# A change to a kernel

A Trainium2 kernel in raw Bass. Each change is traced through the code before it is run; then its result is given, and at the end why.

## The inputs

From the reference program:

~~~python
kernel_name = 'mk_conv_seq_d2_conv_nchw96_r2_b770cd'
~~~

The reference program's inputs, by name, type and shape:

~~~text
x: float32 [4, 48, 128, 128]
L0_conv_norm1_g: float32 [48]
L0_conv_norm1_b: float32 [48]
L0_conv_qkv_w: float32 [144, 48]
L0_conv_qkv_b: float32 [144]
L0_conv_rpb_table: float32 [225, 4]
L0_conv_proj_w: float32 [48, 48]
L0_conv_proj_b: float32 [48]
L0_conv_norm2_g: float32 [48]
L0_conv_norm2_b: float32 [48]
L0_conv_fc1_w: float32 [192, 48]
L0_conv_fc1_b: float32 [192]
L0_conv_fc2_w: float32 [48, 192]
L0_conv_fc2_b: float32 [48]
L0_conv_rel_idx: int32 [64, 64]
L1_conv_w1: float32 [288, 48]
L1_conv_g1: float32 [288]
L1_conv_b1: float32 [288]
L1_conv_m1: float32 [288]
L1_conv_v1: float32 [288]
L1_conv_wd: float32 [288, 1, 3, 3]
L1_conv_gd: float32 [288]
L1_conv_bd: float32 [288]
L1_conv_md: float32 [288]
L1_conv_vd: float32 [288]
L1_conv_w2: float32 [48, 288]
L1_conv_g2: float32 [48]
L1_conv_b2: float32 [48]
L1_conv_m2: float32 [48]
L1_conv_v2: float32 [48]
~~~

## The kernel

This version passes the check below. Parts that the changes do not touch are left out, as marked.

~~~python
from contextlib import ExitStack
import numpy as np
import concourse.bass as bass
from concourse import mybir
F32 = mybir.dt.float32
I32 = mybir.dt.int32
ALU = mybir.AluOpType
ACT = mybir.ActivationFunctionType
AX_X = mybir.AxisListType.X
P = 128
B, C, H, W = 4, 48, 128, 128
WS, NH = 8, 4
HD = C // NH
NT = WS * WS
EPS = 1e-5
ONE = 64
LN_AT, X_AT = (0, ONE), (ONE, 0)
GW = 64
PAIRS = GW // (2 * WS)
TOK = PAIRS * 2 * NT
GROUPS = B * (H // WS) * (W // GW)
VE = HD + 1
MID = 112
HID0 = 4 * C
HID1 = 288
PH, PW = 8, 8
PIN, POUT = (PH + 2) * (PW + 2), PH * PW
PC, PR = 8, 16
PATCHES = PC * PR
MROWS = 112
HALF = PC * PW
SC = HALF + 2
CH = 96
CHUNKS = HID1 // CH
TCH = 32
LOADS = CH // TCH
HALVES = B * 2
STRIPS = GROUPS // 2
EXPANDS = PATCHES // 4
DUNIT = 16
DEPTHS = CH // DUNIT
# ... lines 42 to 44 left out
def bc(ap, axis, n):
    a = ap.unsqueeze(axis)
    shape = list(a.shape)
    shape[axis] = n
    return a.broadcast_to(shape)
def find_bias(nc, d, block, scratch, psum, before_lookups):
    ctx = ExitStack()
    sb = lambda n, s, t=F32: ctx.enter_context(nc.sbuf_tensor(n, s, t))
    sem = lambda n: ctx.enter_context(nc.semaphore(n))
# ... lines 54 to 59 left out
        sem(n) for n in ("t_cleared", "ids_loaded", "table_loaded", "ids_cast", "hot", "looked_up"))
# ... lines 61 to 65 left out
        for dst, src in ((ids[:, :], d["rel_idx"].partition_broadcast(P)), (number[:, :], d["number"])):
            sp.dma_start(dst, src).then_inc(ids_loaded, 16)
        sp.wait_ge(cleared, 1)
        for t, rows in ((0, slice(0, P)), (1, slice(P, d["table"].shape[0]))):
# ... lines 70 to 90 left out
def attention(nc, d):
    with ExitStack() as ctx:
        sb = lambda n, s, t=F32: ctx.enter_context(nc.sbuf_tensor(n, s, t))
        sem = lambda n: ctx.enter_context(nc.semaphore(n))
        ident = sb("ident", [P, P])
        eps = sb("eps", [P, 1])
        w_qk, w_v, w_o = sb("w_qk", [P, 112]), sb("w_v", [P, 2 * C]), sb("w_o", [P, 2 * C])
# ... lines 98 to 116 left out
        on = sb("on", [P, PAIRS, ONE])
        oT = sb("oT", [P, TOK // 2])
        mid = [sb(f"mid{s}", [P, PAIRS, MID]) for s in range(2)]
        psum = ctx.enter_context(nc.psum_tensor("psum1", [P, 8, 512], F32))
# ... lines 121 to 124 left out
        ps_xT, ps_v, ps_y = ps_a[:, 0:TOK // 2], ps_a[:, 0:PAIRS * C], ps_a[:, TOK // 2:TOK // 2 + PAIRS * C]
        ps_o, ps_oT = ps_b[:, 0:PAIRS * NH * VE], ps_b[:, TOK // 2:TOK]
        w_loaded, fixed, w_bias, w_ready = sem("w_loaded"), sem("fixed"), sem("w_bias"), sem("w_ready")
        ident_put, lnrow_put, row_put, rows_loaded = sem("ident_put"), sem("lnrow_put"), sem("row_put"), sem("rows_loaded")
        x_loaded = [sem(f"x_loaded{s}") for s in range(2)]
        bias_put = sem("bias_put")
        stored = [sem(f"mid_stored{s}") for s in range(2)]
# ... lines 132 to 134 left out
        xnT_ready, xnT_copied, qk_ready, q_copied, k_copied = (
            sem(n) for n in ("xnT_ready", "xnT_copied", "qk_ready", "q_copied", "k_copied"))
        v_ready, v_copied, s_ready, top_done, sub_done, exp_done = (
            sem(n) for n in ("v_ready", "v_copied", "s_ready", "top_done", "sub_done", "exp_done"))
        pT_ready, pT_copied, o_ready, rden_done, on_done, oT_ready, oT_copied, y_ready, res_done = (
# ... lines 140 to 151 left out
        def halves(t):
            return t.rearrange("q (a e t) -> q e a t", e=2, t=P)
# ... lines 154 to 161 stand in the diff
                step(i + 1, 1)
            for i in range(GROUPS - 6, GROUPS + 3):
                step(i, i % 2)
        block = ctx.enter_context(nc.Block(name="attention"))
        def shift_rows(pe):
            pe.wait_ge(w_loaded, 16 * W_LOADS)
# ... lines 168 to 170 left out
        def put_bias(eng, write, half):
            eng.wait_ge(looked_up, 1)
            eng.wait_ge(fixed, FIXED)
            cols = slice(NT // 2 * half, NT // 2 * half + NT // 2)
            found = psum[NT * half:NT * half + NT, half, 0:NH * NT // 2].rearrange("q (h m) -> q h m", h=NH)
            for s in range(2):
                write(kb[s][0:NT, :, :, cols], bc(found, 1, 2 * PAIRS)).then_inc(bias_put, 1)
# ... lines 178 to 190 left out
        def _(act):
            act.wait_ge(fixed, W_FIXED)
            for dst, src in ((ident[:, :], d["ident"]), (qkv_w[0:C, :], d["qkv_wT"]), (qkv_w[ONE:ONE + C, :], d["qkv_wT"]),
# ... lines 194 to 197 left out
                act.dma_start(dst, src).then_inc(w_loaded, 16)
            for g in range(2):
                load_x(act, g, g)
            act.wait_ge(row_put, 2)
            for e in range(2):
# ... lines 203 to 209 stand in the diff
            dve.wait_ge(fixed, W_FIXED + 3)
            dve.wait_ge(w_loaded, 16 * W_LOADS)
            for s in range(2):
                last = nc.vector.tensor_copy(qa[s][0:NT, :].rearrange("q (n t) -> q n t", n=2 * PAIRS),
                                             bc(ident[0:NT, 0:NT], 1, 2 * PAIRS))
            last.then_inc(ident_put, 1)
            for e in range(2):
# ... lines 217 to 219 left out
                nc.vector.tensor_scalar(w_qk[r, ONE:ONE + C], qkv_w[r, C:2 * C], ln_g[r, 0:1], None, ALU.mult)\
                    .then_inc(w_ready, 1)
                nc.vector.tensor_scalar(w_v[r, C * e:C * e + C], qkv_w[r, 2 * C:3 * C], ln_g[r, 0:1], None, ALU.mult)\
                    .then_inc(w_ready, 1)
            dve.wait_ge(w_bias, 1)
            nc.vector.tensor_tensor(lnrow[:, :], ps_a[0:1, 0:3 * C], qkv_b[:, :], ALU.add).then_inc(lnrow_put, 1)
# ... lines 226 to 232 stand in the diff
                if has(i - 3):
                    sp.wait_ge(mid_done, i - 2)
                    sp.dma_start(d["tok_mid"][i - 3], mid[1 - s][:, :, :]).then_inc(stored[1 - s], 16)
                if has(i + 2):
                    sp.wait_ge(k_copied, i + 3)
# ... lines 238 to 245 left out
            for s in range(2):
                sp.wait_ge(stored[s], 16 * (GROUPS // 2))
        @block.tensor
        def _(pe):
            pe.wait_ge(w_ready, 6)
# ... lines 251 to 257 stand in the diff
                        at = 256 * (p % 2) + P * h
                        mm = nc.tensor.transpose(ps_p[:, k, at:at + P], prob[1 - s][:, NH * p + 2 * h:NH * p + 2 * h + 2, :],
                                                 ident[:, :])
                mm.then_inc(pT_ready, 1)
            def step(i, s):
                if has(i):
# ... lines 264 to 266 left out
                    for n in range(2 * PAIRS):
                        p, w = divmod(n, 2)
# ... lines 269 to 274 stand in the diff
                        pe.wait_ge(v_copied, i + 1)
                    for a in range(PAIRS // 2):
                        mm = nc.tensor.transpose(ps_xT[:, P * a:P * a + P], xn[s][:, 2 * a:2 * a + 2, :], ident[:, :])
                    mm.then_inc(xnT_ready, 1)
                if has(i - 1):
# ... lines 280 to 292 stand in the diff
                    wait(pe, k_copied, i + 2)
                    for a in range(PAIRS // 2):
                        for e in range(2):
                            r = slice(ONE * e, ONE * e + ONE)
                            mm = nc.tensor.matmul(ps_k[0:112, e, P * a:P * a + P], w_qk[r, :], xnT[s][r, P * a:P * a + P],
                                                  start=True, stop=True)
# ... lines 299 to 310 stand in the diff
                    for p in range(PAIRS):
                        for h in range(2):
                            for w in range(2):
                                at = 2 * VE * (2 * p + h)
                                mm = nc.tensor.matmul(ps_o[NT * w:NT * w + NT, at:at + 2 * VE], probT[:, p, h, NT * w:NT * w + NT],
                                                      vb[1 - s][:, p, h, w, :], start=True, stop=True)
                    mm.then_inc(o_ready, 1)
                if has(i + 1):
                    wait(pe, res_done, i - 1)
                    for a in range(PAIRS // 2):
# ... lines 321 to 327 stand in the diff
                if has(i - 2):
                    dve.wait_ge(o_ready, i - 1)
                    o = ps_o.rearrange("q (p h e) -> q p h e", h=NH, e=VE)
                    nc.vector.reciprocal(rden[:, :].rearrange("q (p h) -> q p h", h=NH), o[:, :, :, HD]).then_inc(rden_done, 1)
# ... lines 332 to 364 left out
                if has(i + 2):
                    dve.wait_ge(qk_ready, i + 3)
                    nc.vector.tensor_copy(halves(qa[s][ONE:ONE + C, :]), ps_k[0:C, :, :].rearrange("q e (a t) -> q e a t", t=P))\
                        .then_inc(q_copied, 1)
                if has(i - 2):
                    dve.wait_ge(res_done, i - 1)
                    nc.vector.tensor_reduce(sums2[s][:, :], m, AX_X, ALU.add).then_inc(sum2_done, 1)
# ... lines 372 to 378 stand in the diff
            def step(i, s):
                def turned_probs(k):
                    act.wait_ge(pT_ready, 2 * i - 1 + k)
                    nc.scalar.activation(probT[:, 2 * k:2 * k + 2, :, :].rearrange("q p h n -> q (p h n)"), ps_p[:, k, :], ACT.Copy)\
                        .then_inc(pT_copied, 1)
                if has(i):
                    act.wait_ge(v_ready, i + 1)
                    v = ps_v.rearrange("q (b h e) -> q b h e", h=2, e=HD)
                    for h in range(2):
                        for w in range(2):
# ... lines 389 to 394 stand in the diff
                if has(i + 3) or has(i - 3):
                    act.wait_ge(sqs_done, i + 4)
                    nc.scalar.activation(lnv[:, :], sq_sums[:, :], ACT.Ln, bias=eps[:, :], scale=1.0 / C).then_inc(ln_done, 1)
                if has(i - 1):
                    turned_probs(0)
                if has(i + 3) or has(i - 3):
                    act.wait_ge(ln_done, i + 4)
                    if has(i + 2):
                        wait(act, xn_done, i + 3)
# ... lines 404 to 412 stand in the diff
                    act.wait_ge(qk_ready, i + 3)
                    if has(i):
                        act.wait_ge(keys_put[s], keys_of(i, s))
                    nc.scalar.activation(halves(kk[s][ONE:ONE + C, :]),
                                         ps_k[ONE:ONE + C, :, :].rearrange("q e (a t) -> q e a t", t=P), ACT.Copy)\
                        .then_inc(k_copied, 1)
# ... lines 419 to 425 stand in the diff
                if has(i - 3):
                    pool.wait_ge(cen2_done, i - 2)
                    pool.wait_ge(sqs_done, i + 3)
                    nc.gpsimd.tensor_tensor(sq[:, PAIRS:2 * PAIRS, :], cen2[1 - s][:, :, :], cen2[1 - s][:, :, :], ALU.mult)\
# ... lines 430 to 435 left out
                if has(i - 3):
                    pool.wait_ge(rstd_done, i + 4)
                    nc.gpsimd.tensor_tensor(mid[1 - s][:, :, LN_AT[1 - s]:LN_AT[1 - s] + C], cen2[1 - s][:, :, :], bc(rstd[:, PAIRS:2 * PAIRS], 2, C), ALU.mult)\
                        .then_inc(mid_done, 1)
                if has(i + 4):
                    pool.wait_ge(cen_done, i + 5)
# ... lines 442 to 448 stand in the diff
        used = [0]
        def sb(name, shape):
            size = int(np.prod(shape[1:]))
            at, used[0] = used[0], used[0] + size
# ... lines 453 to 457 left out
        sem = lambda n: ctx.enter_context(nc.semaphore(n))
        ident = sb("ident2", [P, P])
        fc1 = sb("fc1", [P, HID0])
        g, b = sb("g2", [P, 1]), sb("b2", [C, 1])
        w1 = sb("w1", [P, HID0])
        w2 = sb("w2", [P, NT])
        w2r = [sb(f"w2r{k}", [P, NT]) for k in range(2)]
        b1, b1r = sb("b1", [P, 1]), sb("b1r", [P, 1])
        b2c = sb("b2c", [P, 1])
# ... lines 467 to 470 left out
        y = [sb(f"y{s}", [P, WS, GW + 2]) for s in range(2)]
        assert used[0] <= PATCHES * CH - 5 * HID1
# ... lines 473 to 504 stand in the diff
                    wait(sp, turned, j - 1)
                    sp.dma_start(mid[s][:, :, :, :].rearrange("q k p e -> q k (p e)"),
                                 d["mid_strips"][j]).then_inc(loaded[s], 16)
            def step(j, t):
                s = t % 2
                load(j + 3, 1 - s)
                if has(j - 1):
                    sp.wait_ge(y_done, j)
                    for k in range(2):
                        x0 = (GW + 1) * k
                        sp.dma_start(d["img_strips"][:, j - 1, :, x0:x0 + GW + 1], y[1 - s][64 * k:64 * k + C, :, k:k + GW + 1])\
                            .then_inc(stored[1 - s], 16)
# ... lines 517 to 528 stand in the diff
                    pe.wait_ge(loaded[1 - s], 8 * (j + 1 - (1 - s)) + 16)
                    wait(pe, ln_copied, j + 1)
                    wait(pe, x_copied, j + 1)
                    for k in range(2):
                        for p in range(PAIRS):
                            mm = nc.tensor.transpose(ps_t[0:MID, k, P * p:P * p + P], mid[1 - s][:, k, p, :], ident[:, :])
                    mm.then_inc(turned, 1)
                if has(j - 1):
                    pe.wait_ge(gelu_done, 4 * j - 2)
                    wait(pe, y_done, j - 2)
                    for half in range(2):
# ... lines 540 to 542 left out
                        for c in range(0, TOK, n):
                            for k in range(2):
                                mm = nc.tensor.matmul(ps_y[64 * k:64 * k + 64, 1 - s, c:c + n],
# ... lines 546 to 549 left out
                if has(j):
# ... lines 551 to 553 left out
                    for rest in range(2):
                        for c in range(0, TOK, COLS):
                            cols = slice(c, c + COLS)
                            for k in range(2):
                                rows = slice(ONE * k, ONE * k + ONE)
                                dst, w = (ps_r[k][:, cols], w1[rows, P:HID0]) if rest else (ps_h[:, k, cols], w1[rows, 0:P])
# ... lines 560 to 566 stand in the diff
                nc.vector.memset(t[...], 0.0)
            nc.vector.memset(b2c[:, :], 0.0).then_inc(fixed, 1)
# ... lines 569 to 580 stand in the diff
                    wait(dve, y_done, j - 2)
                    dve.wait_ge(turned, j + 2)
                    nc.vector.tensor_copy(lnT[1 - s][ONE:ONE + C, :], ps_t[LN_AT[1]:LN_AT[1] + C, 1, :])
                    for k in range(2):
                        r = slice(64 * k, 64 * k + C)
                        last = nc.vector.tensor_scalar(xT[(t + 1) % 4][r, :], ps_t[X_AT[k]:X_AT[k] + C, k, :], b2c[r, 0:1], None,
                                                       ALU.add)
                    last.then_inc(x_copied, 1)
                if has(j - 1):
                    dve.wait_ge(x_copied, j)
                    dve.wait_ge(y_ready, j)
                    wait(dve, stored[1 - s], 16 * (j - 1 - (1 - s)))
# ... lines 593 to 602 stand in the diff
                    act.wait_ge(turned, j + 2)
                    nc.scalar.activation(lnT[1 - s][0:C, :], ps_t[LN_AT[0]:LN_AT[0] + C, 0, :], ACT.Copy).then_inc(ln_copied, 1)
                if has(j):
                    for k in range(2):
                        act.wait_ge(hid_ready, 4 * j + k + 1)
                        nc.scalar.activation(hid[s][:, k, :], ps_h[:, k, :], ACT.Gelu, bias=b1[:, 0:1]).then_inc(gelu_done, 1)
                    for k in range(2):
# ... lines 610 to 616 stand in the diff
        sem = lambda n: ctx.enter_context(nc.semaphore(n))
        ident = sb("ident3", [P, P])
        eps = sb("eps3", [P, 1])
        w1 = sb("ew", [P, CHUNKS, CH])
        w2 = sb("pw", [P, CHUNKS, NT])
        q = {n: sb(f"q_{n}", [CH, C]) for n in "gvt"}
        c2 = {n: sb(f"c_{n}", [P, 1]) for n in "gbmvt"}
        scale = sb("dscale", [P, HID1])
        SLOTS = 5
        SIDE = HALF // 2 + 2
        BIAS = (C, ONE + C)
        PART = 8
        PCOLS = 128
        piece = [sb(f"piece{s}", [P, PH + 2, SIDE]) for s in range(SLOTS)]
        xp = [sb(f"xp{s}", [P, PATCHES // 2, PIN]) for s in range(2)]
        h1 = sb("h1", [P, CH, PATCHES])
        room = sb("room", [P, PATCHES * CH])
        e = {n: room[:, PATCHES * CH - HID1 * (j + 1):PATCHES * CH - HID1 * j].rearrange("q (k c) -> q k c", c=CH)
             for j, n in enumerate("gbmvt")}
        h2 = room[:, 0:PATCHES // 2 * CH].rearrange("q (p c) -> q p c", c=CH)
        mats = [sb(f"mats{s}", [P, TCH, POUT]) for s in range(LOADS)]
        h2T = [sb(f"h2T{s}", [P, 2, PART * POUT]) for s in range(2)]
        y = sb("yc", [P, PR * PH, PC // 2 * PW])
        psum = ctx.enter_context(nc.psum_tensor("psum2", [P, 8, 512], F32))
        ring = [psum[:, s, :] for s in range(4)]
        ps_t = psum[:, 4:6, :]
        ps_y = [psum[:, 6 + s, :] for s in range(2)]
        fixed, w_loaded, root, w_ready = sem("c_fixed"), sem("c_loaded"), sem("c_root"), sem("c_ready")
# ... lines 645 to 648 left out
        dn = {n: mats[-1][0:MROWS, :, :].rearrange("q c o -> q (c o)")[:, HID1 * j:HID1 * j + HID1] for j, n in enumerate("vgmb")}
        dn["t"] = scale[0:MROWS, :]
        unit_ready, unit_act, unit_dve = sem("unit_ready"), sem("unit_act"), sem("unit_dve")
        turned, copied = sem("c_turned"), sem("c_copied")
        y_ready, y_done, y_stored = sem("c_y_ready"), sem("c_y_done"), [sem(f"c_y_stored{k}") for k in range(2)]
        img_stored = [sem(f"img_stored{s}") for s in range(2)]
        mlp_gelu, mlp_done = sem("gelu_done"), sem("m_y_done")
        STEPS = [(pc, a, PART) for a in range(0, PR, PART) for pc in range(PC // 2)]
        NSTEP = len(STEPS)
        def schedule(eng, first, chunk):
            first()
            with eng.Fori(0, HALVES // 2 - 1, 1) as b:
                for hx in range(2):
                    for c in range(CHUNKS):
                        chunk(b, hx, c, False)
            for hx in range(2):
                for c in range(CHUNKS):
                    chunk(HALVES // 2 - 1, hx, c, hx == 1 and c == CHUNKS - 1)
        LEAD = 3
        BLOCKS = PR // PART
        PER_BLOCK = NSTEP // BLOCKS
        def units_at(n):
            lo, hi = (0, LEAD) if n == 0 else (LEAD + 2 * (n - 1), LEAD + 2 * n)
            return range(2 * min(lo, EXPANDS // 2), 2 * min(hi, EXPANDS // 2), 2)
# ... lines 673 to 679 stand in the diff
            return slot_of[:j].count(slot_of[j])
        def place_of(j):
# ... lines 682 to 687 stand in the diff
        READY = [sum(2 * n for n in PARTS[:d]) for d in range(DEPTHS + 1)]
        ACT_OUT = [2 * sum(PARTS[:d]) + (2 if d else 0) for d in range(DEPTHS + 1)]
        DVE_OUT = [2 * sum(PARTS[1:d]) for d in range(DEPTHS + 1)]
# ... lines 691 to 715 left out
        block = ctx.enter_context(nc.Block(name="mlp_conv"))
# ... lines 717 to 722 left out
        def close_borders(pool, hx, h):
            def ones(r):
                at = ONE * r + 32
                return xp[hx][at:at + 32, :, :].rearrange("k (c j) (r x) -> k c j r x", j=PR, x=PW + 2)
# ... lines 727 to 733 left out
            for r in range(2):
                nc.gpsimd.memset(ones(r)[:, :, 0, 0, :], 0.0)
                last = nc.gpsimd.memset(ones(r)[:, :, PR - 1, H - PH * (PR - 1) + 1:, :], 0.0)
            last.then_inc(border_set, 1)
        def scale_mats(pool, k):
            for s in range(LOADS):
                pool.wait_ge(*((mats_loaded[s], 16 * k) if k else (mats_begun[s], 16)))
                at = CH * (k % CHUNKS) + TCH * s
                m = mats[s][0:MROWS, :, :]
                nc.gpsimd.tensor_tensor(m, m, bc(scale[0:MROWS, at:at + TCH], 2, POUT), ALU.mult).then_inc(mats_scaled, 1)
                pool.wait_ge(mats_scaled, LOADS * k + s + 1)
        def piece_rows(j):
            lo, hi = max(PH * j - 1, 0), min(PH * j + PH + 1, H)
# ... lines 747 to 755 stand in the diff
                nc.gpsimd.memset(t, value).then_inc(fixed, 1)
                pool.wait_ge(fixed, n + 1)
            loads = [(ident[:, :], d["ident"]), (w1[0:C, :, :], d["w1T"]), (w1[ONE:ONE + C, :, :], d["w1T"])]
            loads += [(e[n], d[f"bn1_{n}"].partition_broadcast(P)) for n in "gbmv"]
            loads += [(w2[0:CH, k, 0:C], d["w2T"][CH * k:CH * k + CH, :]) for k in range(CHUNKS)]
# ... lines 761 to 767 stand in the diff
                pool.dma_start(mats[s][0:MROWS, :, :], d["taps"][s]).then_inc(mats_begun[s], 16)
            nc.gpsimd.memset(y[:, 0:H // 2, :], 0.0).then_inc(y_stored[0], 32)
            pool.wait_ge(y_stored[0], 32)
            nc.gpsimd.memset(y[:, H // 2:H - PH, :], 0.0).then_inc(y_done, 1)
            pool.wait_ge(y_done, 1)
# ... lines 773 to 791 left out
            for k in range(HALVES * CHUNKS):
# ... lines 793 to 796 left out
                for j in range(PR):
                    slot, _ = place_of(j)
                    pool.wait_ge(piece_loaded[slot], 32 * (PER_HALF[slot] * (h - 1) + nth_in_slot(j) + 1))
                    if j:
                        pool.wait_ge(cut, PR * h + j)
                    else:
                        pool.wait_ge(border_set, 2 * h)
# ... lines 804 to 810 stand in the diff
            for s in range(2):
                sp.wait_ge(img_stored[s], 32 * (STRIPS // 2))
            def load_half(b, hx, h):
                for j in range(PR):
                    slot, nth = place_of(j)
                    wait(sp, cut, PR * h + nth)
# ... lines 817 to 841 left out
        def _(pe):
# ... lines 843 to 849 left out
            def emptied(k, d):
                pe.wait_ge(unit_act, act_before_depthwise(k, d))
                pe.wait_ge(unit_dve, dve_before_depthwise(k, d))
            def expand(k, c, hx, j):
                for u in range(2):
                    bank_free(k, j + u)
                for p in range(4):
                    for u in range(2):
                        rows = slice(ONE * u, ONE * u + ONE)
                        mm = nc.tensor.matmul(ring[(j + u) % 4][0:PIN, p:4 * CH:4], xp[hx][rows, 2 * j + p, :],
                                              w1[rows, c, :], start=True, stop=True)
                        if p == 3:
                            mm.then_inc(unit_ready, 1)
            def depthwise(k, d):
                if d % (DEPTHS // LOADS) == 0:
                    pe.wait_ge(mats_scaled, LOADS * k + d // (DEPTHS // LOADS) + 1)
                if d == 0:
                    emptied(k, 0)
                if d >= 2:
                    emptied(k, d - 1)
                for n in range(DUNIT // 2):
                    if d == 1 and n == 4:
                        pe.wait_ge(y_done, NSTEP * k + 1)
# ... lines 873 to 879 stand in the diff
            def first():
                pe.wait_ge(mlp_gelu, 4 * STRIPS)
                pe.wait_ge(mlp_done, STRIPS)
# ... lines 883 to 885 left out
                depthwise(0, 0)
            def chunk(b, hx, c, last):
                k = number(b, hx, c)
                for u in range(1, DEPTHS):
# ... lines 890 to 928 stand in the diff
                    evacuate_expand(j).then_inc(unit_act, 1)
            def filtered(k):
                for d in range(DEPTHS):
                    for part in range(PARTS[d]):
# ... lines 933 to 936 left out
            def chunk(b, hx, c, last):
                k = number(b, hx, c)
                filtered(k)
                for n in range(NSTEP):
                    if not last:
# ... lines 942 to 948 stand in the diff
                    act.wait_ge(img_stored[s], 32 * (STRIPS // 2))
# ... lines 950 to 979 stand in the diff
                    evacuate_expand(j + 1).then_inc(unit_dve, 1)
            def filtered(k):
                for d in range(1, DEPTHS):
                    for part in range(PARTS[d]):
                        dve.wait_ge(unit_ready, ready_before_depthwise(k) + READY[d] + 2 * part + 2)
                        for r in range(2):
                            evacuate_depthwise(False, d, 1, part, r).then_inc(unit_dve, 1)
            def add(n, b, hx, c, k):
                pc, a, m = STEPS[n]
                dve.wait_ge(y_ready, NSTEP * k + n + 1)
                rows = slice(PH * a, PH * (a + m))
                cols = slice(PW * pc, PW * pc + PW)
                dst = y[:, rows, cols]
                src = ps_y[n % 2][:, 0:POUT * m].rearrange("q (r x) -> q r x", x=PW)
# ... lines 994 to 1033 left out
def kernel(**inputs):
# ... lines 1035 to 1040 left out
    arrays = {
# ... lines 1042 to 1046 left out
        "n2_g": L0("norm2_g").reshape(C, 1), "n2_b": L0("norm2_b").reshape(C, 1),
        "fc1_wT": L0("fc1_w").T, "fc1_b": L0("fc1_b").reshape(HID0, 1),
# ... lines 1049 to 1054 stand in the diff
        for n in "gbmv":
            arrays[f"{bn}_{n}"] = L1(n + k)
# ... lines 1057 to 1068 left out
~~~

## The check

Each version is built for the chip and then run in the instruction-level simulator with its race detector on. The run must end, and the outputs must be finite and agree with the reference within bounds. A version can fail by a data race, a semaphore race, a deadlock, NaN or inf, wrong values, a read of memory that it has not written, or a refusal by the build. The simulator fills memory that was never written with NaN and refuses most reads of bytes that still belong to an earlier tile.

## Change 1, to the kernel above

~~~diff
--- before.py
+++ after.py
@@ -154,8 +154,10 @@
         W_FIXED, FIXED = 3, 23
         def has(g):
             return not isinstance(g, int) or 0 <= g < GROUPS
-        def schedule(eng, step):
+        def schedule(eng, step, begin=None, at=0):
             for i in range(-4, 6):
+                if begin and i == at:
+                    begin(eng)
                 step(i, i % 2)
             with eng.Fori(6, GROUPS - 7, 2) as i:
                 step(i, 0)
@@ -203,7 +205,6 @@
                 row = slice(ONE * e + C, ONE * e + C + 1)
                 act.dma_start(w_qk[row, :], qk_row[:, :]).then_inc(rows_loaded, 16)
                 act.dma_start(w_v[row, C * e:C * e + C], lnrow[:, 2 * C:3 * C]).then_inc(rows_loaded, 16)
-            put_bias(act, lambda dst, src: nc.scalar.activation(dst, src, ACT.Copy), 1)
         @block.vector
         def _(dve):
             nc.vector.memset(eps[:, :], EPS)
@@ -226,7 +227,6 @@
             dve.wait_ge(lnrow_put, 1)
             nc.vector.tensor_scalar(qk_row[:, 0:C], lnrow[:, 0:C], HD ** -0.5, None, ALU.mult).then_inc(row_put, 1)
             nc.vector.tensor_copy(qk_row[:, ONE:ONE + C], lnrow[:, C:2 * C]).then_inc(row_put, 1)
-            put_bias(dve, nc.vector.tensor_copy, 0)
         @block.sync
         def _(sp):
             def step(i, s):
@@ -251,7 +251,6 @@
             pe.wait_ge(rows_loaded, 16 * 4)
             pe.wait_ge(ident_put, 1)
             pe.wait_ge(fixed, FIXED)
-            pe.wait_ge(bias_put, 4)
             def turn_probs(i, s, k):
                 for p in range(PAIRS // 2 * k, PAIRS // 2 * (k + 1)):
                     for h in range(2):
@@ -269,6 +268,11 @@
                         mm = nc.tensor.matmul(ps_s[NT * w:NT * w + NT, p // 2, 256 * (p % 2):256 * (p % 2) + 256],
                                               qa[s][:, NT * n:NT * n + NT], kb[s][:, n, :, :], start=True, stop=True)
                     mm.then_inc(s_ready, 1)
+                if has(i - 2):
+                    pe.wait_ge(on_done, i - 1)
+                    for a in range(PAIRS // 2):
+                        mm = nc.tensor.transpose(ps_oT[:, P * a:P * a + P], on[:, 2 * a:2 * a + 2, :], ident[:, :])
+                    mm.then_inc(oT_ready, 1)
                 if has(i + 2):
                     pe.wait_ge(xn_done, i + 3)
                     if has(i):
@@ -280,13 +284,16 @@
                     pe.wait_ge(exp_done, i)
                     wait(pe, pT_copied, 2 * i - 2)
                     turn_probs(i, s, 0)
-                if has(i - 2):
-                    pe.wait_ge(on_done, i - 1)
-                    for a in range(PAIRS // 2):
-                        mm = nc.tensor.transpose(ps_oT[:, P * a:P * a + P], on[:, 2 * a:2 * a + 2, :], ident[:, :])
-                    mm.then_inc(oT_ready, 1)
                 if has(i - 1):
                     turn_probs(i, s, 1)
+                if has(i - 2):
+                    pe.wait_ge(oT_copied, i - 1)
+                    if has(i + 2):
+                        pe.wait_ge(xnT_copied, i + 3)
+                    for a in range(PAIRS // 2):
+                        mm = nc.tensor.matmul(ps_y[:, 2 * C * a:2 * C * a + 2 * C], oT[:, P * a:P * a + P], w_o[:, :],
+                                              start=True, stop=True)
+                    mm.then_inc(y_ready, 1)
                 if has(i + 2):
                     pe.wait_ge(xnT_copied, i + 3)
                     wait(pe, q_copied, i + 2)
@@ -299,12 +306,6 @@
                     mm.then_inc(qk_ready, 1)
                 elif has(i):
                     pe.wait_ge(v_copied, i + 1)
-                if has(i - 2):
-                    pe.wait_ge(oT_copied, i - 1)
-                    for a in range(PAIRS // 2):
-                        mm = nc.tensor.matmul(ps_y[:, 2 * C * a:2 * C * a + 2 * C], oT[:, P * a:P * a + P], w_o[:, :],
-                                              start=True, stop=True)
-                    mm.then_inc(y_ready, 1)
                 if has(i - 1):
                     pe.wait_ge(pT_copied, 2 * i)
                     pe.wait_ge(v_copied, i)
@@ -321,7 +322,7 @@
                         mm = nc.tensor.matmul(ps_v[:, 2 * C * a:2 * C * a + 2 * C], xnT[1 - s][:, P * a:P * a + P], w_v[:, :],
                                               start=True, stop=True)
                     mm.then_inc(v_ready, 1)
-            schedule(pe, step)
+            schedule(pe, step, lambda pe: pe.wait_ge(bias_put, 4))
         @block.vector
         def _(dve):
             def step(i, s):
@@ -372,7 +373,7 @@
                     dve.wait_ge(sum2_done, i - 1)
                     nc.vector.scalar_tensor_tensor(cen2[s][:, :, :], bc(sums2[s][:, :], 2, C), -1.0 / C, m,
                                                    ALU.mult, ALU.add).then_inc(cen2_done, 1)
-            schedule(dve, step)
+            schedule(dve, step, lambda dve: put_bias(dve, nc.vector.tensor_copy, 0), -1)
         @block.scalar
         def _(act):
             nc.scalar.preload_act_table_set("natural_log_exp_and_others")
@@ -389,6 +390,9 @@
                             dst = vb[s][NT * h:NT * h + NT, :, :, w, VE * h:VE * h + HD].rearrange("q p k e -> q (p k) e")
                             last = nc.scalar.activation(dst, v[NT * w:NT * w + NT, :, h, :], ACT.Copy)
                     last.then_inc(v_copied, 1)
+                if has(i - 2):
+                    act.wait_ge(oT_ready, i - 1)
+                    nc.scalar.activation(oT[:, :], ps_oT, ACT.Copy).then_inc(oT_copied, 1)
                 if has(i + 2):
                     act.wait_ge(xnT_ready, i + 3)
                     nc.scalar.activation(xnT[s][:, :], ps_xT, ACT.Copy).then_inc(xnT_copied, 1)
@@ -404,9 +408,6 @@
                     if has(i - 4):
                         act.wait_ge(mid_done, i - 3)
                     nc.scalar.activation(rstd[:, :], lnv[:, :], ACT.Exp, scale=-0.5).then_inc(rstd_done, 1)
-                if has(i - 2):
-                    act.wait_ge(oT_ready, i - 1)
-                    nc.scalar.activation(oT[:, :], ps_oT, ACT.Copy).then_inc(oT_copied, 1)
                 if has(i - 1):
                     turned_probs(1)
                 if has(i + 2):
@@ -419,7 +420,7 @@
                 if has(i):
                     act.wait_ge(sub_done, i + 1)
                     nc.scalar.activation(prob[s][:, :, :], prob[s][:, :, :], ACT.Exp).then_inc(exp_done, 1)
-            schedule(act, step)
+            schedule(act, step, lambda act: put_bias(act, lambda dst, src: nc.scalar.activation(dst, src, ACT.Copy), 1), -1)
         @block.gpsimd
         def _(pool):
             def step(i, s):
@@ -442,7 +443,7 @@
                     wait(pool, sqs_done, i + 4)
                     nc.gpsimd.tensor_tensor(sq[:, 0:PAIRS, :], cen[s][:, :, :], cen[s][:, :, :], ALU.mult).then_inc(sq_done, 1)
             schedule(pool, step)
-def mlp(nc, d, block, room, psum, stored, emptied):
+def mlp(nc, d, block, room, psum, stored, emptied, roots_on_act, fold_on_dve):
     REST = HID0 - P
     COLS = 256
     with ExitStack() as ctx:
@@ -473,32 +474,34 @@
         ps_t, ps_h, ps_y = psum[:, 0:2, :], psum[:, 2:4, :], psum[:, 5:7, :]
         ps_r = [psum[0:REST, 4, :], psum[REST:P, 7, :]]
         fixed, w_loaded, w_bias, w_ready = sem("m_fixed"), sem("m_loaded"), sem("m_bias"), sem("m_ready")
+        ident_loaded = sem("m_ident")
         loaded = [sem(f"mid_loaded{s}") for s in range(2)]
         gelu_done, y_done = emptied
         turned, ln_copied, x_copied, hid_ready, y_ready = (
             sem(n) for n in ("m_turned", "m_ln_copied", "m_x_copied", "m_hid_ready", "m_y_ready"))
         def has(j):
             return not isinstance(j, int) or 0 <= j < STRIPS
-        def schedule(eng, step):
+        def schedule(eng, step, early=None, late=None):
             for j in range(-1, 4):
+                if j == 0 and early:
+                    early(eng)
                 step(j, j % 4)
             with eng.Fori(4, STRIPS - 7, 4) as j:
                 for t in range(4):
                     step(j + t if t else j, t)
             for j in range(STRIPS - 4, STRIPS + 1):
+                if late and j > STRIPS - 4:
+                    late(eng, j - STRIPS + 3)
                 step(j, j % 4)
         @block.sync
         def _(sp):
             for s in range(2):
                 sp.dma_start(mid[s][:, :, :, :].rearrange("q k p e -> q k (p e)"), d["mid_strips"][s])\
                     .then_inc(loaded[s], 16)
+            sp.dma_start(ident[:, :], d["ident"]).then_inc(ident_loaded, 16)
             sp.wait_ge(fixed, 1)
-            for dst, src in ((ident[:, :], d["ident"]), (b[:, :], d["n2_b"]), *((fc1[at:at + C, :], d["fc1_wT"]) for at in LN_AT),
-                             *((g[at:at + C, :], d["n2_g"]) for at in LN_AT),
-                             (w2[:, 0:C], d["fc2_wT"][0:P, :]), (w2r[0][0:REST, 0:C], d["fc2_wT"][P:HID0, :]),
-                             (w2r[1][REST:P, 0:C], d["fc2_wT"][P:HID0, :]), (b1[:, :], d["fc1_b"][0:P, :]),
-                             (b1r[0:REST, :], d["fc1_b"][P:HID0, :]), (b1r[REST:P, :], d["fc1_b"][P:HID0, :]),
-                             (b2c[0:C, :], d["fc2_b"]), (b2c[ONE:ONE + C, :], d["fc2_b"])):
+            for dst, src in ((b[:, :], d["n2_b"]), *((fc1[at:at + C, :], d["fc1_wT"]) for at in LN_AT),
+                             *((g[at:at + C, :], d["n2_g"]) for at in LN_AT)):
                 sp.dma_start(dst, src).then_inc(w_loaded, 16)
             def load(j, s):
                 if has(j):
@@ -517,12 +520,14 @@
             schedule(sp, step)
         @block.tensor
         def _(pe):
-            pe.wait_ge(w_loaded, 16 * 14)
-            nc.tensor.matmul(ps_y[:, 0, 0:1], fc1[0:C, 0:P], b[:, :], start=True, stop=True)
-            for k in range(2):
-                mm = nc.tensor.matmul(ps_y[REST * k:REST * k + REST, 0, 1:2], fc1[0:C, P:HID0], b[:, :], start=True, stop=True)
-            mm.then_inc(w_bias, 1)
-            pe.wait_ge(w_ready, 2)
+            pe.wait_ge(ident_loaded, 16)
+            def early(pe):
+                pe.wait_ge(w_loaded, 16 * 13)
+                nc.tensor.matmul(ps_y[:, 0, 0:1], fc1[0:C, 0:P], b[:, :], start=True, stop=True)
+                for k in range(2):
+                    mm = nc.tensor.matmul(ps_y[REST * k:REST * k + REST, 0, 1:2], fc1[0:C, P:HID0], b[:, :], start=True, stop=True)
+                mm.then_inc(w_bias, 1)
+                pe.wait_ge(w_ready, 2)
             def step(j, t):
                 s = t % 2
                 if has(j + 1):
@@ -560,7 +565,7 @@
                                 mm = nc.tensor.matmul(dst, w, lnT[s][rows, cols], start=True, stop=True)
                                 if c + COLS == TOK:
                                     mm.then_inc(hid_ready, 1)
-            schedule(pe, step)
+            schedule(pe, step, early)
         @block.vector
         def _(dve):
             for t in (w1, w2, w2r[0], w2r[1]):
@@ -569,12 +574,13 @@
             for t in (*lnT, *xT, *y):
                 last = nc.vector.memset(t[...], 0.0)
             last.then_inc(w_ready, 1)
-            dve.wait_ge(w_loaded, 16 * 14)
-            for at in LN_AT:
-                nc.vector.tensor_scalar(w1[at:at + C, :], fc1[at:at + C, :], g[at:at + C, 0:1], None, ALU.mult)
-            dve.wait_ge(w_bias, 1)
-            nc.vector.tensor_tensor(b1[:, :], b1[:, :], ps_y[:, 0, 0:1], ALU.add)
-            nc.vector.tensor_tensor(b1r[:, :], b1r[:, :], ps_y[:, 0, 1:2], ALU.add).then_inc(w_ready, 1)
+            dve.wait_ge(w_loaded, 16 * 13)
+            def early(dve):
+                for at in LN_AT:
+                    nc.vector.tensor_scalar(w1[at:at + C, :], fc1[at:at + C, :], g[at:at + C, 0:1], None, ALU.mult)
+                dve.wait_ge(w_bias, 1)
+                nc.vector.tensor_tensor(b1[:, :], b1[:, :], ps_y[:, 0, 0:1], ALU.add)
+                nc.vector.tensor_tensor(b1r[:, :], b1r[:, :], ps_y[:, 0, 1:2], ALU.add).then_inc(w_ready, 1)
             def step(j, t):
                 s = t % 2
                 if has(j + 1):
@@ -593,10 +599,19 @@
                     px = lambda ap: ap.rearrange("q (n r c) -> q n r c", r=WS, c=WS)
                     nc.vector.tensor_tensor(y[1 - s][:, :, 1:GW + 1].rearrange("q r (n c) -> q n r c", c=WS),
                                             px(ps_y[:, 1 - s, :]), px(xT[(t + 3) % 4][:, :]), ALU.add).then_inc(y_done, 1)
-            schedule(dve, step)
+            schedule(dve, step, early, fold_on_dve)
         @block.scalar
         def _(act):
-            act.wait_ge(w_ready, 2)
+            act.wait_ge(fixed, 1)
+            for dst, src in ((b2c[0:C, :], d["fc2_b"]), (b2c[ONE:ONE + C, :], d["fc2_b"]),
+                             (b1[:, :], d["fc1_b"][0:P, :]), (b1r[0:REST, :], d["fc1_b"][P:HID0, :]),
+                             (b1r[REST:P, :], d["fc1_b"][P:HID0, :]), (w2[:, 0:C], d["fc2_wT"][0:P, :]),
+                             (w2r[0][0:REST, 0:C], d["fc2_wT"][P:HID0, :]), (w2r[1][REST:P, 0:C], d["fc2_wT"][P:HID0, :])):
+                act.dma_start(dst, src).then_inc(w_loaded, 16)
+            act.wait_ge(w_ready, 1)
+            def early(act):
+                roots_on_act(act)
+                act.wait_ge(w_ready, 2)
             def step(j, t):
                 s = t % 2
                 if has(j + 1):
@@ -610,7 +625,7 @@
                         act.wait_ge(hid_ready, 4 * j + k + 3)
                         r = slice(REST * k, REST * k + REST)
                         nc.scalar.activation(hid[s][r, 2, :], ps_r[k], ACT.Gelu, bias=b1r[r, 0:1]).then_inc(gelu_done, 1)
-            schedule(act, step)
+            schedule(act, step, early)
 def conv(nc, d):
     with ExitStack() as ctx:
         sb = lambda n, s: ctx.enter_context(nc.sbuf_tensor(n, s, F32))
@@ -673,7 +688,7 @@
         assert units_at(NSTEP - 1) and not units_at(NSTEP)
         def more(b, hx):
             return not (hx == 1 and isinstance(b, int))
-        FIXED = 2 + 5 + 2 + SLOTS + 2 + LOADS + 2 + 2 * SLOTS
+        FIXED = 2 + 5 + 2 + SLOTS + 1 + 2 * SLOTS
         slot_of = [0] + [1 + j % (SLOTS - 2) for j in range(1, PR - 1)] + [SLOTS - 1]
         PER_HALF = [slot_of.count(s) for s in range(SLOTS)]
         def nth_in_slot(j):
@@ -682,6 +697,8 @@
             s = slot_of[j]
             before = [i for i in range(j) if slot_of[i] == s]
             return s, before[-1] + 1 if before else max(i for i in range(PR) if slot_of[i] == s) + 1 - PR
+        def turned_at(n, last):
+            return psum[:, 0:2, :] if last and n % 2 else ps_t
         def number(b, hx, c):
             return 2 * CHUNKS * b + CHUNKS * hx + c
         PARTS = [1] * (DEPTHS - 1) + [2]
@@ -747,9 +764,8 @@
             return lo, hi, lo - (PH * j - 1)
         @block.gpsimd
         def _(pool):
-            constants = [(t[...], 0.0) for t in (w1, w2, *c2.values(), *h2T, *piece, *xp)]
-            constants += [(t[96:P, :, :], 0.0) for t in mats]
-            constants += [(h1[96:P, :, :], 1.0), (eps[:, :], EPS)]
+            constants = [(t[...], 0.0) for t in (w1, w2, *c2.values(), *h2T, *piece)]
+            constants += [(eps[:, :], EPS)]
             constants += [(t[at:at + 32, :, :], 1.0) for t in piece for at in (32, ONE + 32)]
             assert len(constants) == FIXED
             for n, (t, value) in enumerate(constants):
@@ -761,7 +777,8 @@
             loads += [(q[n][:, :], d[f"bn2_{n}"].partition_broadcast(CH)) for n in "gv"]
             loads += [(c2[n][r:r + C, :], d[f"bn2_{n}"].rearrange("(c a) -> c a", a=1)) for n in "gbmv" for r in (0, ONE)]
             loads += [(dn[n], d[f"{n}d"].partition_broadcast(MROWS)) for n in "vgmb"]
-            assert len(loads) == 24
+            loads += [(h1[CH:MROWS, :, :].rearrange("q c n -> q (c n)"), d["ones"].partition_broadcast(MROWS - CH))]
+            assert len(loads) == 25
             for dst, src in loads:
                 pool.dma_start(dst, src).then_inc(w_loaded, 16)
             for s in range(LOADS - 1):
@@ -804,7 +821,42 @@
                     cut_piece(h % 2, j)
                 close_borders(pool, h % 2, h)
                 pool.wait_ge(border_set, 2 * h + 2)
-        mlp(nc, d, block, room, psum, img_stored, (mlp_gelu, mlp_done))
+        def roots_on_act(act):
+            act.wait_ge(w_loaded, 16 * 25)
+            nc.scalar.activation(e["t"], e["v"], ACT.Sqrt, bias=eps[:, :]).then_inc(root, 1)
+            nc.scalar.activation(q["t"][:, :], q["v"][:, :], ACT.Sqrt, bias=eps[0:CH, :]).then_inc(root, 1)
+            nc.scalar.activation(c2["t"][:, :], c2["v"][:, :], ACT.Sqrt, bias=eps[:, :]).then_inc(root, 1)
+            nc.scalar.activation(dn["t"], dn["v"], ACT.Sqrt, bias=eps[0:MROWS, :]).then_inc(root, 1)
+        def fold_on_dve(dve, part):
+            if part == 0:
+                dve.wait_ge(root, 4)
+                for t in (e, q, c2, dn):
+                    last = nc.vector.reciprocal(t["v"][...], t["t"][...])
+                last.then_inc(w_ready, 1)
+            elif part == 1:
+                dve.wait_ge(w_ready, 1)
+                for t in (e, q, c2, dn):
+                    last = nc.vector.tensor_tensor(t["t"][...], t["v"][...], t["g"][...], ALU.mult)
+                last.then_inc(w_ready, 1)
+            elif part == 2:
+                dve.wait_ge(w_ready, 2)
+                for t in (e, c2, dn):
+                    nc.vector.tensor_tensor(t["m"][...], t["m"][...], t["t"][...], ALU.mult)
+                nc.vector.tensor_tensor(w1[:, :, :], w1[:, :, :], e["t"], ALU.mult)
+                nc.vector.tensor_tensor(w2[0:CH, :, 0:C], w2[0:CH, :, 0:C], bc(q["t"][:, :], 1, CHUNKS), ALU.mult)\
+                    .then_inc(w_ready, 1)
+            elif part == 3:
+                dve.wait_ge(w_ready, 3)
+                for t in (e, c2, dn):
+                    last = nc.vector.tensor_tensor(t["b"][...], t["b"][...], t["m"][...], ALU.subtract)
+                last.then_inc(w_ready, 1)
+                dve.wait_ge(w_ready, 4)
+                for at, row in zip((32, ONE + 32), BIAS):
+                    lanes = slice(at, at + 32)
+                    last = nc.vector.scalar_tensor_tensor(
+                        w1[lanes, :, :], e["b"][lanes, :, :], ident[lanes, row:row + 1], w1[lanes, :, :], ALU.mult, ALU.add)
+                last.then_inc(w_ready, 1)
+        mlp(nc, d, block, room, psum, img_stored, (mlp_gelu, mlp_done), roots_on_act, fold_on_dve)
         @block.sync
         def _(sp):
             sp.wait_ge(fixed, FIXED)
@@ -873,7 +925,8 @@
                     for u in range(2):
                         ch = DUNIT * d + DUNIT // 2 * u + n
                         bank = psum[POUT * u:POUT * u + POUT, 4 * (d % 2) + u + 2 * (n // 4), :]
-                        mm = nc.tensor.matmul(bank[:, n % 4:4 * PATCHES:4], mats[ch // TCH][:, ch % TCH, :], h1[:, ch, :],
+                        mm = nc.tensor.matmul(bank[:, n % 4:4 * PATCHES:4], mats[ch // TCH][0:MROWS, ch % TCH, :],
+                                              h1[0:MROWS, ch, :],
                                               start=True, stop=True)
                         if (n + 1) % (DUNIT // 2 // PARTS[d]) == 0:
                             mm.then_inc(unit_ready, 1)
@@ -890,39 +943,43 @@
                     depthwise(k, u)
                 if not last and c == CHUNKS - 1:
                     pe.wait_ge(border_set, 2 * (2 * b + hx + 2))
+                def project(n):
+                    pe.wait_ge(copied, NSTEP * k + n + 1)
+                    if n >= 2:
+                        pe.wait_ge(y_done, NSTEP * k + n)
+                    for at in range(0, POUT * PART, PCOLS):
+                        for r in range(2):
+                            mm = nc.tensor.matmul(ps_y[n % 2][64 * r:64 * r + 64, at:at + PCOLS], w2[:, c, :],
+                                                  h2T[n % 2][:, r, at:at + PCOLS], start=True, stop=True)
+                    mm.then_inc(y_ready, 1)
+                def turn(n):
+                    pc, a, _ = STEPS[n]
+                    for p in range(PART):
+                        for r in range(2):
+                            rows = slice(POUT * r, POUT * r + POUT)
+                            mm = nc.tensor.transpose(turned_at(n, last)[0:CH, r, POUT * p:POUT * p + POUT],
+                                                     h2[rows, PR * pc + a + p, :], ident[rows, rows])
+                    mm.then_inc(turned, 1)
+                if last:
+                    emptied(k, DEPTHS)
+                    turn(0)
+                    for n in range(NSTEP):
+                        if n + 1 < NSTEP:
+                            turn(n + 1)
+                        project(n)
+                    return
                 for n in range(NSTEP + 1):
-                    if not last:
-                        for j in units_at(n):
-                            expand(k + 1, (c + 1) % CHUNKS, (hx + 1) % 2 if c == CHUNKS - 1 else hx, j)
-                        if n == NSTEP:
-                            depthwise(k + 1, 0)
-                    elif n == 0:
-                        emptied(k, DEPTHS)
+                    for j in units_at(n):
+                        expand(k + 1, (c + 1) % CHUNKS, (hx + 1) % 2 if c == CHUNKS - 1 else hx, j)
+                    if n == NSTEP:
+                        depthwise(k + 1, 0)
                     if n >= 1:
-                        pe.wait_ge(copied, NSTEP * k + n)
-                        if n >= 3:
-                            pe.wait_ge(y_done, NSTEP * k + n - 1)
-                        for at in range(0, POUT * PART, PCOLS):
-                            for r in range(2):
-                                mm = nc.tensor.matmul(ps_y[(n - 1) % 2][64 * r:64 * r + 64, at:at + PCOLS], w2[:, c, :],
-                                                      h2T[(n - 1) % 2][:, r, at:at + PCOLS], start=True, stop=True)
-                        mm.then_inc(y_ready, 1)
+                        project(n - 1)
                     if n < NSTEP:
-                        pc, a, m = STEPS[n]
-                        for p in range(m):
-                            for r in range(2):
-                                rows = slice(POUT * r, POUT * r + POUT)
-                                mm = nc.tensor.transpose(ps_t[0:CH, r, POUT * p:POUT * p + POUT], h2[rows, PR * pc + a + p, :],
-                                                         ident[rows, rows])
-                        mm.then_inc(turned, 1)
+                        turn(n)
             schedule(pe, first, chunk)
         @block.scalar
         def _(act):
-            act.wait_ge(w_loaded, 16 * 24)
-            nc.scalar.activation(e["t"], e["v"], ACT.Sqrt, bias=eps[:, :]).then_inc(root, 1)
-            nc.scalar.activation(q["t"][:, :], q["v"][:, :], ACT.Sqrt, bias=eps[0:CH, :]).then_inc(root, 1)
-            nc.scalar.activation(c2["t"][:, :], c2["v"][:, :], ACT.Sqrt, bias=eps[:, :]).then_inc(root, 1)
-            nc.scalar.activation(dn["t"], dn["v"], ACT.Sqrt, bias=eps[0:MROWS, :]).then_inc(root, 1)
             def expanded(k, which):
                 for j in which:
                     act.wait_ge(unit_ready, ready_before_expand(k) + j + 1)
@@ -942,7 +999,7 @@
                         expanded(k + 1, units_at(n))
                     act.wait_ge(turned, NSTEP * k + n + 1)
                     nc.scalar.activation(h2T[n % 2][0:CH, :, :],
-                                         ps_t[0:CH, :, 0:POUT * PART], ACT.Copy).then_inc(copied, 1)
+                                         turned_at(n, last)[0:CH, :, 0:POUT * PART], ACT.Copy).then_inc(copied, 1)
             def first():
                 expanded(0, range(0, EXPANDS, 2))
                 for s in range(2):
@@ -950,30 +1007,6 @@
             schedule(act, first, chunk)
         @block.vector
         def _(dve):
-            dve.wait_ge(root, 4)
-            for t in (e, q, c2, dn):
-                last = nc.vector.reciprocal(t["v"][...], t["t"][...])
-            last.then_inc(w_ready, 1)
-            dve.wait_ge(w_ready, 1)
-            for t in (e, q, c2, dn):
-                last = nc.vector.tensor_tensor(t["t"][...], t["v"][...], t["g"][...], ALU.mult)
-            last.then_inc(w_ready, 1)
-            dve.wait_ge(w_ready, 2)
-            for t in (e, c2, dn):
-                nc.vector.tensor_tensor(t["m"][...], t["m"][...], t["t"][...], ALU.mult)
-            nc.vector.tensor_tensor(w1[:, :, :], w1[:, :, :], e["t"], ALU.mult)
-            nc.vector.tensor_tensor(w2[0:CH, :, 0:C], w2[0:CH, :, 0:C], bc(q["t"][:, :], 1, CHUNKS), ALU.mult)\
-                .then_inc(w_ready, 1)
-            dve.wait_ge(w_ready, 3)
-            for t in (e, c2, dn):
-                last = nc.vector.tensor_tensor(t["b"][...], t["b"][...], t["m"][...], ALU.subtract)
-            last.then_inc(w_ready, 1)
-            dve.wait_ge(w_ready, 4)
-            for at, row in zip((32, ONE + 32), BIAS):
-                lanes = slice(at, at + 32)
-                last = nc.vector.scalar_tensor_tensor(
-                    w1[lanes, :, :], e["b"][lanes, :, :], ident[lanes, row:row + 1], w1[lanes, :, :], ALU.mult, ALU.add)
-            last.then_inc(w_ready, 1)
             def expanded(k, which):
                 for j in which:
                     dve.wait_ge(unit_ready, ready_before_expand(k) + j + 2)
@@ -1049,6 +1082,7 @@
         "fc2_wT": L0("fc2_w").T, "fc2_b": L0("fc2_b").reshape(C, 1),
         "w1T": L1("w1").T, "taps": placed_taps(L1("wd")), "w2T": L1("w2").T,
         "ident": np.eye(P, dtype=np.float32),
+        "ones": np.ones(CH * PATCHES, np.float32),
         "number": np.arange(2 * P, dtype=np.float32).reshape(2, P).T,
     }
     for k, bn in (("1", "bn1"), ("2", "bn2")):
~~~

### Trace

1. Hunks in order.
   - Attention `schedule` gains `begin`/`at`. `put_bias` moves to just before step -1 on Vector and Scalar. PE's `bias_put` wait moves to just before step 0.
   - PE: the `oT` transposes move before the `xnT` ones, and the `ps_y` matmuls before qk. Scalar: the `oT` copy moves up.
   - `mlp`: new `ident_loaded`, 13 weight DMAs split 5/8 over SP and Scalar, `early`/`late` hooks.
   - conv: `turned_at` (banks 0:2 or 4:6), `FIXED` shrinks, the memsets of `xp`, `mats` and `h1` go, and a DMA of ones into `h1[96:112]` arrives (25 loads).
   - Roots and fold move into the `mlp` hooks. Depthwise contracts over 0:MROWS. The last chunk turns one step ahead. `ones` joins the arrays.

2. Bias move. `kb` is first read by the `ps_s` matmul in `if has(i)`, first at i=0, and `pe.wait_ge(bias_put, 4)` stands before step 0. Each of two engines gives two increments, total 4. Does PE overwrite banks 0 and 1 (`psum[..., half, ...]`) in steps -4 to -1? It writes `ps_xT`/`ps_v` in `ps_a`, and `ps_k`. The bank map (lines 121-124) is left out. `ps_a` already holds the shift-row result around the lookups. Nothing printed puts `ps_k` on the bias banks, so no fault is shown.

3. `put_bias` also waited for `fixed` 23, and steps -4 to -2 now run before that on Vector and Scalar. `qa` and `kk` writes follow `qk_ready`, and `xnT` follows `xnT_ready`. PE still waits `fixed, FIXED` before its steps, so those are covered. `eps` is written by Vector before the work that raises `sqs_done`, on which Scalar's Ln waits. The lookup scratch and the writer of `xn` are in left-out lines.

4. `oT` order. PE step i waits `on_done, i-1`. Vector step i starts with `o_ready, i-1`, which PE gave in step i-1, so no loop arises. Scalar step i waits `oT_ready, i-1` after the v copy, and PE gives it before anything that needs a later Scalar action of step i. At i=2 the values are 1 and 1; at i=60, 59 and 59; at i=129, 128 and 128. `oT` is overwritten only after `oT_ready`, which follows the previous `ps_y` matmul in PE order.

5. Bank of `ps_a`. The new `ps_y` write must not meet Scalar's read of `ps_xT`: `if has(i + 2): pe.wait_ge(xnT_copied, i + 3)` precedes it. For i=126 and 127 that branch is off, and the `elif has(i): pe.wait_ge(v_copied, i + 1)` now comes after the write. Can Scalar still be reading `ps_v`? PE has waited `oT_copied, i-1`, and Scalar copies v before `oT` in the same step. The Trainium skill (PSUM page) says ScalarE's queue is strict FIFO and engine-attached updates fire on completion, so 125 at i=126 implies v copy 126 is done. Vector's read of `ps_y` for the previous group precedes its next `on`, which `on_done` covers. In `ps_b`, `ps_oT` is written after `on_done`, and `ps_o` after `oT_copied`.

6. `mlp` weights. SP: b, two fc1, two g = 5. Scalar: two b2c, b1, two b1r, w2, two w2r = 8. The sum 13 matches 16*13 in both waits, which ask for the full count. Both queues wait `fixed` 1, which follows the w2 memsets. `ident` is not memset, so its early load is free, and PE waits 16. Step -1 on PE needs only `ident` and `mid`. Scalar writes `lnT` after `w_ready` 1, raised after the `lnT` memsets. Vector reads `b2c` in step -1 after `w_loaded` 208. `early` on PE gives `w_bias`, Vector then gives `w_ready` 2, and PE and Scalar wait for it before step 0 uses w1 and b1.

7. Roots. Scalar waits conv `w_loaded` 400. Count: 3+4+3+2+8+4 = 24, plus ones = 25. Pool issues these on its own `fixed` counts alone, so no dependence on `mlp` is seen. `e` lies above `PATCHES * CH - 5 * HID1`, which the `mlp` assert keeps clear. Late parts: j = STRIPS-3 to STRIPS give 0, 1, 2, 3, all four once. `w_ready` goes 1, 2, 3, 4, 5 with the same same-engine waits as in the removed block, and `root` 4 comes from step 0 time.

8. `FIXED`: the tuple has w1, w2 = 2, c2 5, h2T 2, piece 5, eps 1, ones strips 10, total 25. The formula gives 2+5+2+5+1+10 = 25.

9. Removed memsets. `mats` rows 112:128 are unwritten, but the matmul now reads `[0:MROWS]`, as do `scale_mats` and the taps loads. `h1[96:112]` gets 12288 ones per partition, matching CH*PATCHES, and the 16 rows match `MROWS - CH`. Rows 96 to 99 are overwritten by evacuation (PIN=100). Scalar's evacuation follows its 400 wait, and Vector's follows `root`. Rows 100 to 111 stay ones.

10. `xp` loses its zeroing. Expand reads 64 rows by 100 pixels. Pieces are fully memset and have ones at 32:64. Their 10 rows by 34 columns hold four patches of 10 columns at pitch 8 (24+10 = 34), and 16 pieces times 4 give the 64 patches. The cut body is left out. Dedicated slots for the first and last piece, and `close_borders` fixing row 0 and row 9 afterwards, fit whole-window copies, so no printed line leaves a hole.

11. Last chunk. `emptied(k, DEPTHS)` frees every bank, then turn(0) goes to 4:6 and turn(1) to 0:2. turn(2) is issued after project(0), which waited `copied` NSTEP*k+1. turn(3) follows project(1), with +2; turn(7) follows project(5), with +6. Does Scalar overwrite `h2T[n % 2]` while project(n-2) reads it? `turned` for n is raised by a transpose issued after project(n-2), and the Trainium skill's TensorE page says MATMULs complete in program order. Scalar uses `turned_at(n, last)` too. `y_done` for project(n) is NSTEP*k+n with Pool's initial 1, the old value shifted by the index. In other chunks the expand, depthwise, project, turn order is kept.

12. Weighing. No certain fault appears. The riskiest new access is the `ps_y` write at i=126 and 127 ahead of the `v_copied` wait, closed by `pe.wait_ge(oT_copied, i - 1)` and Scalar's order. Residual risk lies in the left-out bank map, the lookup scratch and `cut_piece`. The forecast is a pass.

Verdict before the run: it passes the check (chance of passing: 77 in 100).

### Result

The version failed with a data race.

~~~text
RaceCondition: Single-core race (core 0)
WRITE(room) without proper synchronization with prior op WRITE(room) which is DVE instruction #1437, but this WRITE is only synchronized with DVE instructions through #1436.
Prior Instruction I-3675 : DVE Memset out=[dt.float32@room_set+2501:[[12288, 128], [1, 512]]] mode=Const constant=0 
Current Instruction I-3685 : DVE TensorCopy wait:S[m_turned]>=1 out=[dt.float32@room_set+788933:[[12288, 48], [1, 512]]] in=[dt.float32@psum2_set+262656:[[4096, 48], [1, 512]]] 
~~~

## Trying a fix

Both numbered writes are Vector's: Memset I-3675, which is DVE #1437, and TensorCopy I-3685. 788933 - 2501 = 64 * 12288, so the copy hits the memset's 512 columns from partition 64: `lnT[0][ONE:ONE + C]` in step -1. Its `w_loaded` wait covers Vector only up to the `fixed` increment on the `b2c` memset, evidently #1436. The `lnT`, `xT` and `y` memsets follow and raise `w_ready` to 1. Formerly PE waited `w_ready` 2 before its transposes, so `turned` covered them. The change moved that wait into `early`, after step -1; Scalar received a wait for 1, Vector none. Vector must wait for 1 before step -1. Its setup is the place: PE need not be held, and one wait also covers `xT` and `y`.

~~~diff
--- before.py
+++ after.py
@@ -576,4 +576,5 @@
             last.then_inc(w_ready, 1)
             dve.wait_ge(w_loaded, 16 * 13)
+            dve.wait_ge(w_ready, 1)
             def early(dve):
                 for at in LN_AT:
~~~

The last of the `lnT`, `xT` and `y` memsets gives `w_ready` 1, so the new wait orders all of them before step -1. The increment stands earlier in Vector's own stream and needs nothing from another engine, so no deadlock arises. The increment to 2 comes after the wait, and after the count for which Scalar waits. The remaining risk is a later fault hidden by this one, chiefly `xp` without its memset, since `cut_piece` is not printed. Chance of passing: 82 in 100.

The patched version passed the check.

The run confirms that one wait on Vector removes the reported race and that no fault stood behind it; the patched version was not run on a chip. The patch cures the fault. It gives up no part of the change and makes Vector wait only for its own memsets. The left-out `cut_piece` remained a guess in the forecast. The pass speaks for the whole, and no single hunk was tested alone.

## Why change 1 failed

The rule comes from the message: a Vector write over bytes of an earlier Vector write needs synchronization that covers that earlier write, a wait or an explicit drain. Before the change PE waited `w_ready` 2 ahead of every step, so `turned` carried the completion of the memsets to Vector.

On a chip harm is unlikely. The Trainium skill (VectorE page) has the next op, if it is held, start once the pipe empties, though it denies that this is a visibility fence. Its measured stale cases are read-after-write, removed by one intervening Vector op, and several memsets intervene here (not run).

The trace in hindsight. Step 6 went wrong. It wrote "Scalar writes `lnT` after `w_ready` 1" and, for Vector, only "Vector reads `b2c` in step -1 after `w_loaded` 208". It never asked what orders Vector's own writes of `lnT` and `xT` after Vector's own memsets, so program order was assumed to suffice.

The same step noted "Step -1 on PE needs only `ident` and `mid`", which marks the lost path. The printed code gave a warning: the fold keeps `dve.wait_ge(w_ready, 1)` and its successors between dependent Vector instructions, as step 7 observed.

Following `w_loaded` back to `fixed` would have shown the gap. Step 12's "No certain fault appears" falls with step 6. It also looked for the risk in the wrong place: it named the `ps_y` write and the left-out lines, while the fault stood in printed lines of `mlp`. The patched version passed with the counts of steps 6, 7, 8 and 11 unchanged.

To carry over. When a wait is moved off one engine's prologue, check what its later increments used to prove to the other engines, including same-engine overwrites of memset buffers, which this race detector does not accept on program order alone.
